# A change to a kernel

A Trainium2 kernel in Tile for eight cores. Each change is traced through the code before it is run; then its result is given, and at the end why.

## The inputs

From the reference program:

~~~python
kernel_name = 'mk_cond_seq_d1_seqx_r4_0f0baf'
~~~

The reference program's inputs, by name, type and shape, before any split over the cores:

~~~text
x: bfloat16 [2, 1024, 288]
cond_1152: bfloat16 [2, 288]
L0_cond_Wq: bfloat16 [288, 288]
L0_cond_Wk: bfloat16 [288, 288]
L0_cond_Wv: bfloat16 [288, 288]
L0_cond_Wp: bfloat16 [288, 288]
L0_cond_bp: bfloat16 [288]
L0_cond_W1: bfloat16 [288, 1152]
L0_cond_b1: bfloat16 [1152]
L0_cond_W2: bfloat16 [1152, 288]
L0_cond_b2: bfloat16 [288]
L0_cond_Wa: bfloat16 [288, 1728]
L0_cond_ba: bfloat16 [1728]
~~~

## The kernel

This version passes the check below.

~~~python
from contextlib import ExitStack
import numpy as np
import ml_dtypes
import concourse.bass as bass
from concourse import mybir
from concourse.libnrt import (
    PhysicalAddress,
    get_dma_mask_from_physical,
    logical_to_physical_core_id,
)
BF = mybir.dt.bfloat16
F32 = mybir.dt.float32
ACT = mybir.ActivationFunctionType
ALU = mybir.AluOpType
POOL = mybir.EngineType.Pool
BRANCHING = [
    mybir.EngineType.PE,
    mybir.EngineType.Activation,
    mybir.EngineType.DVE,
    mybir.EngineType.Pool,
]
RL_MIN, RL_MAX = 1e-20, 1e25
T, D, H, HD, HID = 1024, 288, 16, 18, 1152
VW = HD + 1
NC3 = 3
CW = 96
EPS = 1e-6
SCALE = 1.0 / float(np.sqrt(HD))
GROUP = [list(range(8))]
def _diagonal_unit(m0, q0):
    return [
        (m0, q0, 128, 0),
        (m0 + 1, q0 + 32, 96, 128),
        (m0 + 3, q0 + 96, 32, 224),
        (m0 + 2, q0 + 64, 64, 256),
    ]
UNITS = {
    "A": _diagonal_unit(0, 0),
    "B1": [(m, 128, 128, 128 * m) for m in range(4)],
    "B2": _diagonal_unit(4, 128),
}
UCOLS = {"A": 320, "B1": 512, "B2": 320}
def input_shard_spec():
    return {
        "x": ("core_a", None, None),
        "cond_1152": ("core_a", None),
    }
def _constants():
    ident = np.eye(128, dtype=np.float32)
    sel = np.zeros((128, 4), np.float32)
    for h in range(4):
        sel[32 * h + HD, h] = 1.0
    base = np.concatenate([ident, sel], axis=1).astype(ml_dtypes.bfloat16)
    p = np.arange(128)[:, None]
    c = np.arange(32)[None, :]
    masks = []
    for j in range(4):
        m = (4 * c + j >= 4 * (p % 32) + p // 32).astype(np.float32)
        masks.append(np.tile(m, (1, 4)))
    return base, np.stack(masks).astype(ml_dtypes.bfloat16)
def heads_view(w, off, n=4):
    a = w[:, off : off + 32]
    return bass.AP(a.tensor, a.offset, [a.ap[0], (HD, n), (1, 32)])
def kernel(tc, ins, outs):
    nc = tc.nc
    x = ins["x"]
    out = outs[0]
    base_np, masks_np = _constants()
    base_d = nc.inline_tensor(base_np, name="const_base")
    masks_d = nc.inline_tensor(masks_np, name="const_masks")
    W = lambda k: ins["L0_cond_" + k]
    with tc.sbuf_pool(name="sb", bufs=1) as sb, tc.sbuf_pool(
        name="wk", bufs=2
    ) as wk, tc.manual_schedule():
        front = ExitStack()
        ps_f = front.enter_context(tc.psum_pool(name="ps_f", bufs=8, reuse_waits="tile"))
        def fmisc(shape, dt, nm):
            return ps_f.tile(shape, dt, name=nm, tag="f")
        ccol = sb.tile([CW, NC3], BF, name="ccol")
        nc.scalar.dma_start(
            out=ccol[:], in_=ins["cond_1152"][0, :].rearrange("(c p) -> p c", p=CW)
        )
        base = sb.tile([128, 132], BF, name="base")
        nc.gpsimd.dma_start(out=base[:], in_=base_d[:, :])
        ident = base[:, 0:128]
        sel4 = base[:, 128:132]
        wa = sb.tile([CW + 1, NC3, 6 * D], BF, name="wa")
        wa_d = W("Wa").rearrange("(c p) n -> p c n", p=CW)
        pid = nc.sync.partition_id()
        j = pid % 4
        xin = sb.tile([128, 2, D], BF, name="xin")
        xr = x[0, :, :].rearrange("(i f) d -> i f d", f=4)
        nc.sync.dma_start(
            out=xin[:],
            in_=xr[:, bass.ds(j, 1), :].rearrange("(t p) o d -> p (t o) d", p=128),
        )
        nc.sync.dma_start(out=wa[0:CW, :, 0 : 2 * D], in_=wa_d[:, :, 0 : 2 * D])
        nc.scalar.dma_start(
            out=wa[CW : CW + 1, 2, :], in_=W("ba").rearrange("(o n) -> o n", o=1)
        )
        WPAD = NC3 * D + 16
        wqd = sb.tile([CW, WPAD], BF, name="wqd")
        wkd = sb.tile([CW, WPAD], BF, name="wkd")
        wv = sb.tile([CW, NC3, D], BF, name="wv")
        def load_qk(t, nm):
            nc.sync.dma_start(
                out=t[:, 0 : NC3 * D].rearrange("p (c n) -> p c n", c=NC3),
                in_=W(nm).rearrange("(c p) n -> p c n", p=CW),
            )
        load_qk(wkd, "Wk")
        nc.sync.dma_start(
            out=wa[0:CW, :, 3 * D : 5 * D], in_=wa_d[:, :, 3 * D : 5 * D]
        )
        nc.sync.dma_start(out=wv[:], in_=W("Wv").rearrange("(c p) n -> p c n", p=CW))
        load_qk(wqd, "Wq")
        for c0 in (2 * D, 5 * D):
            nc.sync.dma_start(out=wa[0:CW, :, c0 : c0 + D], in_=wa_d[:, :, c0 : c0 + D])
        mask = sb.tile([128, 4, 32], BF, name="mask")
        nc.sync.dma_start(
            out=mask[:].rearrange("p a b -> p (a b)"),
            in_=masks_d[bass.ds(j, 1), :, :].rearrange("o p c -> p (o c)"),
        )
        v_all = sb.tile([128, 8 * H * VW + 16], BF, name="v_all")
        nc.vector.memset(v_all[:, 8 * H * VW :], 0.0)
        zz = sb.tile([128, 512], BF, name="zz")
        nc.vector.memset(zz[:].bitcast(F32), 0.0)
        warm = sb.tile([128, 1], F32, name="warm")
        nc.vector.memset(warm[:], 0.0)
        nc.scalar.activation(warm[:], warm[:], ACT.Tanh)
        vl = sb.tile([128, 2, H, VW], BF, name="vl")
        nc.vector.memset(vl[:], 1.0)
        wp = sb.tile([128, 4, D], BF, name="wp")
        nc.vector.memset(wp[:].rearrange("p a b -> p (a b)").bitcast(F32), 0.0)
        nc.vector.memset(wkd[:, NC3 * D :], 0.0)
        nc.vector.memset(wqd[:, NC3 * D :], 0.0)
        scol = sb.tile([CW + 1, NC3], BF, name="scol")
        nc.vector.memset(scol[CW : CW + 1, :], 1.0)
        xmt = [sb.tile([CW + 1, NC3, 128], BF, name=f"xmt{q}") for q in range(2)]
        for q in range(2):
            nc.vector.memset(xmt[q][CW : CW + 1, 2, :], 1.0)
        neghalf = sb.tile([128, 2], F32, name="neghalf")
        nc.gpsimd.memset(neghalf[:], -0.5)
        wp_d = W("Wp").rearrange("(g h d) n -> h d g n", g=4, h=4, d=HD)
        for h in range(4):
            nc.sync.dma_start(out=wp[32 * h : 32 * h + HD, :, :], in_=wp_d[h])
        bpb = sb.tile([128, D], BF, name="bpb")
        b2b = sb.tile([128, D], BF, name="b2b")
        nc.sync.dma_start(
            out=bpb[:], in_=W("bp").rearrange("(o n) -> o n", o=1).broadcast_to([128, D])
        )
        nc.sync.dma_start(
            out=b2b[:], in_=W("b2").rearrange("(o n) -> o n", o=1).broadcast_to([128, D])
        )
        w2 = sb.tile([128, 9, D], BF, name="w2")
        w1 = sb.tile([CW + 1, NC3, HID], BF, name="w1")
        kt_all = sb.tile([128, 2, 2, 4, 2, 128], BF, name="kt_all")
        nc.gpsimd.memset(
            kt_all[:].rearrange("p a b c d e -> p (a b c d e)").bitcast(F32), 0.0
        )
        gath = [sb.tile([128, 2, 4, D], BF, name=f"gath{q}") for q in range(2)]
        note = sb.tile([16, 2, 8, 32], BF, name="note")
        ktl = sb.tile([128, 2, 2, 2, 128], BF, name="ktl")
        qt = sb.tile([128, 4, 256], BF, name="qt")
        ol = [sb.tile([128, D], BF, name=f"ol{q}") for q in range(2)]
        def kk(c):
            return CW + 1 if c == 2 else CW
        def ln_stats(src, n, nm):
            st = wk.tile([128, n, 6], F32, name="st" + nm)
            mv = wk.tile([128, n, 2], F32, name="mv" + nm)
            rs = wk.tile([128, n], F32, name="rs" + nm)
            for t in range(n):
                nc.vector.bn_stats(st[:, t, :], src[:, t, :])
            for t in range(n):
                nc.vector.bn_aggr(mv[:, t, :], st[:, t, :])
            nc.vector.tensor_scalar_add(rs[:], mv[:, :, 1], EPS)
            nc.gpsimd.tensor_tensor(rs[:], rs[:], neghalf[:, 0:n], ALU.pow)
            return mv, rs
        def ln_apply(src, n, dst, mv, rs):
            for t in range(n):
                nc.vector.tensor_scalar(
                    dst[:, t, :], src[:, t, :], mv[:, t, 0:1], rs[:, t : t + 1],
                    ALU.subtract, ALU.mult,
                )
        def transpose_chunk(src, n, c, alloc):
            pt = alloc([CW, n * 128], BF, f"pt{c}")
            for t in range(n):
                nc.tensor.transpose(
                    pt[:, t * 128 : (t + 1) * 128],
                    src[:, t, c * CW : (c + 1) * CW],
                    ident,
                )
            return pt
        def modulate(pt, dst, mod, c, act=True):
            sc = mod[:, 3 + c : 4 + c]
            sh = mod[:, c : c + 1]
            if c == 1 and act:
                nc.scalar.activation(
                    dst[0:CW, c, :], pt[:], ACT.Identity, bias=sh, scale=sc
                )
            else:
                nc.vector.tensor_scalar(
                    dst[0:CW, c, :], pt[:], sc, sh, ALU.mult, ALU.add
                )
        def mod_cols(dst, o0, n, nm, alloc):
            pt = alloc([CW, n], F32, nm)
            for o in range(n):
                for c in range(NC3):
                    nc.tensor.matmul(
                        pt[:, o : o + 1],
                        lhsT=wa[0 : kk(c), c, (o0 + o) * CW : (o0 + o + 1) * CW],
                        rhs=scol[0 : kk(c), c : c + 1],
                        start=(c == 0),
                        stop=(c == 2),
                    )
            return dst, pt
        def mod_evacuate(dst, pt):
            nc.vector.tensor_copy(out=dst[:, 0:3], in_=pt[:, 0:3])
            nc.vector.tensor_scalar_add(dst[:, 3:6], pt[:, 3:6], 1.0)
        def keep_warm(n, pz):
            for _ in range(n):
                nc.tensor.matmul(
                    pz[:], lhsT=zz[:, 0:128], rhs=zz[:], start=True, stop=True
                )
        for count in (3, 2, 2, 1, 1, 1):
            keep_warm(count, fmisc([128, 512], F32, "pz"))
        with tc.collective(
            replica_groups=GROUP,
            shared_outs=[kt_all[:], v_all[:], gath[0][:], gath[1][:], note[:]],
            sems=12,
        ) as cc:
            th0 = sb.tile([CW, NC3], F32, name="th0")
            nc.scalar.activation(th0[:], ccol[:], ACT.Tanh, scale=0.5)
            nc.vector.tensor_scalar(th0[:], th0[:], 1.0, 0.5, ALU.add, ALU.mult)
            nc.vector.tensor_mul(scol[0:CW, :], th0[:], ccol[:])
            sbc = sb.tile([CW + 1, NC3, 128], BF, name="sbc")
            nc.vector.tensor_copy(
                out=sbc[:], in_=scol[:].unsqueeze(2).to_broadcast([CW + 1, NC3, 128])
            )
            mod1 = sb.tile([CW, 6], F32, name="mod1")
            xh = sb.tile([128, 2, D], BF, name="xh")
            mv, rs = ln_stats(xin, 2, "a")
            wkp = sb.tile([CW, NC3, 4, 128], BF, name="wkp")
            wqp = sb.tile([CW, NC3, 4, 128], BF, name="wqp")
            def widen(dst, src, chunks=range(NC3)):
                for c in chunks:
                    nc.vector.tensor_copy(
                        out=dst[:, c].rearrange("p g (h d) -> p (g h) d", d=32),
                        in_=heads_view(src, c * D, 16),
                    )
            widen(wkp, wkd, (0, 1))
            made = mod_cols(mod1, 0, 6, "pmod1", fmisc)
            ln_apply(xin, 2, xh, mv, rs)
            mod_evacuate(*made)
            widen(wkp, wkd, (2,))
            keep_warm(1, fmisc([128, 512], F32, "pz"))
            xm = sb.tile([CW, NC3, 256], BF, name="xm")
            pts = [transpose_chunk(xh, 2, c, fmisc) for c in range(NC3)]
            for c in range(NC3):
                modulate(pts[c], xm, mod1, c)
            mod2 = sb.tile([CW, 6], F32, name="mod2")
            made = mod_cols(mod2, 9, 6, "pmod2", fmisc)
            def project(w, g, dst, act, alloc=fmisc):
                ps = alloc([128, 256], F32, "pp")
                if len(dst.shape) == 3:
                    ev = ps[:].rearrange("p (a b) -> p a b", a=2)
                else:
                    ev = ps[:]
                for c in range(NC3):
                    nc.tensor.matmul(
                        ps[:], lhsT=w[:, c, g], rhs=xm[:, c, :],
                        start=(c == 0), stop=(c == 2),
                    )
                if act:
                    nc.scalar.copy(out=dst, in_=ev)
                else:
                    nc.vector.tensor_copy(out=dst, in_=ev)
            for g in range(2):
                project(wkp, g, ktl[:, :, 0, g], g == 1)
            mod_evacuate(*made)
            widen(wqp, wqd)
            for t in range(2):
                pv = fmisc([128, D], F32, "pv")
                for c in range(NC3):
                    nc.tensor.matmul(
                        pv[:],
                        lhsT=xm[:, c, t * 128 : (t + 1) * 128],
                        rhs=wv[:, c, :],
                        start=(c == 0),
                        stop=(c == 2),
                    )
                dst = vl[:, t, :, 0:HD]
                srcv = pv[:].rearrange("p (h d) -> p h d", d=HD)
                if t == 0:
                    nc.vector.tensor_copy(out=dst, in_=srcv)
                else:
                    nc.scalar.copy(out=dst, in_=srcv)
            for g in range(2):
                project(wqp, g, qt[:, g], g % 2 == 1)
            for g in range(2):
                project(wkp, 2 + g, ktl[:, :, 1, g], True)
            def phys(arm, rank):
                return logical_to_physical_core_id(
                    arm.logical - arm.logical % 8 + rank, arm.node_id_4, trn_type="TRN2"
                )
            def send_peers(arm, sem, pieces):
                r = arm.logical % 8
                ranks = [(r & 4) | ((r + 1 + k) & 3) for k in range(4)]
                for rk in ranks:
                    ph = phys(arm, rk)
                    pa = PhysicalAddress.from_phys(ph, node_id=arm.node_id_4)
                    cc.remote_dma_fused(
                        [
                            bass.RemoteDMATransfer(
                                dma_engine_mask=get_dma_mask_from_physical(
                                    int(arm) % 128, ph
                                ),
                                pieces=[
                                    (
                                        [bass.Src(src)],
                                        [
                                            bass.Dst(
                                                dst, rid=pa.rid, pnc=pa.pnc,
                                                write_sem=sem.sem,
                                            )
                                        ],
                                    )
                                    for src, dst in pieces
                                ],
                            )
                        ],
                        local_sem=cc.sems[7],
                    )
            def k_pieces(me, half, gp):
                return [
                    (
                        ktl[32 * h : 32 * h + HD, half, gp].rearrange("p a b -> p (a b)"),
                        kt_all[32 * h : 32 * h + HD, half, gp, me].rearrange(
                            "p a b -> p (a b)"
                        ),
                    )
                    for h in range(4)
                ]
            def v_piece(me, m):
                return (
                    vl[32 * (m % 4) : 32 * (m % 4) + 32, m // 4].rearrange(
                        "p h d -> p (h d)"
                    ),
                    v_all[32 * me : 32 * me + 32, m * H * VW : (m + 1) * H * VW],
                )
            for arm in tc.SwitchCoreId([POOL], n=128):
                me = arm.logical % 4
                send_peers(arm, cc.sems[0], k_pieces(me, 0, 0))
                send_peers(arm, cc.sems[1], [v_piece(me, m) for m in range(4)])
                send_peers(arm, cc.sems[2], k_pieces(me, 0, 1))
                send_peers(arm, cc.sems[3], k_pieces(me, 1, 0) + k_pieces(me, 1, 1))
                send_peers(arm, cc.sems[4], [v_piece(me, m) for m in range(4, 8)])
            nc.gpsimd.dma_start(out=w2[:], in_=W("W2").rearrange("(c p) n -> p c n", p=128))
            nc.gpsimd.dma_start(out=w1[0:CW], in_=W("W1").rearrange("(c p) n -> p c n", p=CW))
            nc.gpsimd.dma_start(
                out=w1[CW : CW + 1, 2, :], in_=W("b1").rearrange("(o n) -> o n", o=1)
            )
            HALF = 4 * H * VW
            cc.wait_inc(cc.sems[0], 64, acquire=[kt_all[:, 0, 0]])
            cc.wait_inc(cc.sems[1], 64, acquire=[v_all[:, 0:HALF]])
            cc.wait_inc(cc.sems[2], 64, acquire=[kt_all[:, 0, 1]])
            cc.wait_inc(cc.sems[3], 64, acquire=[kt_all[:, 1]])
            cc.wait_inc(cc.sems[4], 64, acquire=[v_all[:, HALF:]])
            kt = sb.tile([128, 2, 2, 8, 4, 32], BF, name="kt")
            def reorder(gp, half):
                for g2 in range(2):
                    m0 = 4 * half
                    nc.vector.tensor_copy(
                        out=kt[:, gp, g2, m0 : m0 + 4].rearrange("p m j i -> p j m i"),
                        in_=kt_all[:, half, gp, :, g2].rearrange(
                            "p j (m i) -> p j m i", m=4
                        ),
                    )
            reorder(0, 0)
            front.close()
            attn = ExitStack()
            ps_s = attn.enter_context(
                tc.psum_pool(name="ps_s", bufs=3, reuse_waits="tile")
            )
            ps_c = attn.enter_context(
                tc.psum_pool(name="ps_c", bufs=1, reuse_waits="tile")
            )
            ps_m = attn.enter_context(
                tc.psum_pool(name="ps_m", bufs=1, reuse_waits="tile")
            )
            def misc(shape, dt, nm):
                return ps_m.tile(shape, dt, name=nm, tag="misc")
            def big(shape, dt, nm):
                return ps_s.tile(shape, dt, name=nm, tag="s")
            wps = sb.tile([128, 4, D], BF, name="wps")
            xb = sb.tile([128, 2, D], F32, name="xb")
            b2g = sb.tile([128, D], F32, name="b2g")
            w2s = sb.tile([128, 9, D], BF, name="w2s")
            gh = sb.tile([128, D], BF, name="gh")
            def gate(col, nm):
                pg = misc([128, D], F32, nm)
                for c in range(NC3):
                    nc.tensor.matmul(
                        pg[:],
                        lhsT=sbc[0 : kk(c), c, :],
                        rhs=wa[0 : kk(c), c, col : col + D],
                        start=(c == 0),
                        stop=(c == 2),
                    )
                return pg
            def gated_weights():
                p1 = gate(2 * D, "g_msa")
                yield
                g1 = sb.tile([128, D], BF, name="g1")
                nc.vector.tensor_copy(out=g1[:], in_=p1[:])
                bg = sb.tile([128, D], F32, name="bg")
                nc.gpsimd.tensor_mul(bg[:], g1[:], bpb[:])
                nc.gpsimd.tensor_add(
                    xb[:], xin[:], bg[:].unsqueeze(1).to_broadcast([128, 2, D])
                )
                cc.wait_inc(
                    cc.sems[7], 20 * 16, acquire_for_writing=[ktl[:], vl[:]],
                    block_collective=True,
                )
                nc.gpsimd.tensor_mul(
                    wps[:], wp[:], g1[:].unsqueeze(1).to_broadcast([128, 4, D])
                )
                yield
                p2 = gate(5 * D, "g_mlp")
                yield
                g2 = sb.tile([128, D], BF, name="g2")
                nc.vector.tensor_copy(out=g2[:], in_=p2[:])
                nc.gpsimd.tensor_scalar_mul(gh[:], g2[:], 0.5)
                nc.gpsimd.tensor_mul(b2g[:], g2[:], b2b[:])
                yield
            def scores(kind, g):
                s = [big([128, 2, 512], F32, f"s{i}") for i in range(2)]
                for m, q0, n, off in UNITS[kind]:
                    for h4 in range(4):
                        r0 = 32 * h4
                        nc.tensor.matmul(
                            s[h4 // 2][:, h4 % 2, off : off + n],
                            lhsT=kt[r0 : r0 + HD, g // 2, g % 2, m].rearrange(
                                "p j i -> p (j i)"
                            ),
                            rhs=qt[r0 : r0 + HD, g, q0 : q0 + n],
                            start=True,
                            stop=True,
                        )
                return s
            def expo(kind, s, p):
                ncol = UCOLS[kind]
                nc.scalar.activation(p[:, :, 0:ncol], s[:, :, 0:ncol], ACT.Exp, scale=SCALE)
            def causal(kind, p):
                if kind != "B1":
                    v = p[:, :, 0:384].rearrange("p h (b c) -> p h b c", c=128)[..., 0:32]
                    m_ = mask[:, 0:3, :].unsqueeze(1)
                    nc.vector.tensor_mul(v, v, m_.to_broadcast([128, 4, 3, 32]))
                    v = p[:, :, 224:256]
                    m_ = mask[:, 0, :].unsqueeze(1)
                    nc.vector.tensor_mul(v, v, m_.to_broadcast([128, 4, 32]))
            def context(kind, g, p, ctx):
                for i, (m, q0, n, off) in enumerate(UNITS[kind]):
                    for h4 in range(4):
                        h = 4 * g + h4
                        c0 = g * 128 + q0 % 128
                        nc.tensor.matmul(
                            ctx[32 * h4 : 32 * h4 + 32, c0 : c0 + n],
                            lhsT=v_all[:, (m * H + h) * VW : (m * H + h) * VW + 32],
                            rhs=p[:, h4, off : off + n],
                            start=(i == 0 and kind != "B2"),
                            stop=False,
                            skip_group_check=True,
                            tile_position=(0, 32 * h4),
                        )
            def add_zeros(g, count, ctx):
                done = 0
                while done < count:
                    n = min(4 - g, count - done)
                    c0 = g * 128
                    nc.tensor.matmul(
                        ctx[0:32, c0 : c0 + 128 * n],
                        lhsT=zz[:, 0:32],
                        rhs=zz[:, 0 : 128 * n],
                        start=False,
                        stop=False,
                        skip_group_check=True,
                        tile_position=(0, 0),
                    )
                    done += n
            o_again = sb.tile([128, D], BF, name="o_again")
            ok = sb.tile([128, 32], BF, name="ok")
            flag = sb.tile([1, 1], mybir.dt.int32, name="flag")
            total = sb.tile([1, 1], F32, name="total")
            ones = sb.tile([128, 1], BF, name="ones")
            nc.gpsimd.memset(ones[:], 1.0)
            rl_all = sb.tile([128, 32], F32, name="rl_all")
            low = sb.tile([128, 32], BF, name="low")
            high = sb.tile([128, 32], BF, name="high")
            def check_sums():
                nc.gpsimd.tensor_scalar(low[:], rl_all[:], RL_MIN, None, ALU.is_ge)
                nc.gpsimd.tensor_scalar(high[:], rl_all[:], RL_MAX, None, ALU.is_le)
                nc.gpsimd.tensor_mul(ok[:], low[:], high[:])
            def normalize(parts, cn, ctx, alloc, first):
                gs = sum(parts, [])
                n = len(gs)
                cs = wk.tile([128, n, 128], BF, name="cs")
                for part in parts:
                    i, k = part[0] - gs[0], len(part)
                    nc.vector.tensor_copy(
                        out=cs[:, i : i + k].rearrange("p g q -> p (g q)"),
                        in_=ctx[:, part[0] * 128 : (part[0] + k) * 128],
                    )
                    yield
                pl = alloc([128, 4 * n], F32, "pl")
                for i in range(n):
                    nc.tensor.matmul(
                        pl[:, 4 * i : 4 * i + 4], lhsT=cs[:, i], rhs=sel4,
                        start=True, stop=True,
                    )
                yield
                rl = rl_all[:, first : first + 4 * n]
                nc.vector.reciprocal(rl, pl[:])
                rb = wk.tile([128, n, 4, 32], BF, name="rb")
                nc.vector.tensor_copy(
                    out=rb[:].rearrange("p n h r -> p (n h) r"),
                    in_=rl.unsqueeze(2).to_broadcast([128, 4 * n, 32]),
                )
                yield
                pb = alloc([128, n, 128], F32, "pb")
                for i in range(n):
                    nc.tensor.matmul(
                        pb[:, i], lhsT=rb[:, i].rearrange("p a b -> p (a b)"), rhs=ident,
                        start=True, stop=True,
                    )
                yield
                nc.vector.tensor_mul(cn[:, gs[0] : gs[0] + n, :], cs[:], pb[:])
                yield
            def tail_tiles(q):
                t = lambda nm, shape, dt: sb.tile(shape, dt, name=f"{nm}_{q}")
                return dict(
                    x1=t("x1", [128, 1, D], F32),
                    x2=t("x2", [128, 1, D], BF),
                    x1b=t("x1b", [128, D], F32),
                    u=t("u", [128, 9, 128], BF),
                    tt=[t(f"tt{k}", [128, 384], F32) for k in range(3)],
                )
            tiles_of = [tail_tiles(q) for q in range(2)]
            def tail(qb, cn, banks, again=False):
                po = banks("po", [128, D], F32)
                for g in range(3):
                    nc.tensor.matmul(
                        po[:], lhsT=cn[:, g, :], rhs=wps[:, g, :],
                        start=(g == 0), stop=False,
                    )
                if qb == 1:
                    yield
                nc.tensor.matmul(
                    po[:], lhsT=cn[:, 3, :], rhs=wps[:, 3, :], start=False, stop=True
                )
                yield
                x1, x2, x1b, u, tts = (
                    tiles_of[qb][nm] for nm in ("x1", "x2", "x1b", "u", "tt")
                )
                nc.vector.tensor_add(x1[:, 0, :], po[:], xb[:, qb, :])
                mv, rs = ln_stats(x1, 1, "m")
                nc.gpsimd.tensor_add(x1b[:], x1[:, 0, :], b2g[:])
                if qb == 0 and not again:
                    for c3 in range(2):
                        nc.gpsimd.tensor_mul(
                            w2s[:, 3 * c3 : 3 * c3 + 3],
                            w2[:, 3 * c3 : 3 * c3 + 3],
                            gh[:].unsqueeze(1).to_broadcast([128, 3, D]),
                        )
                yield
                ln_apply(x1, 1, x2, mv, rs)
                yield
                xm = xmt[qb]
                pts = banks("pt", [CW, NC3, 128], BF)
                for c in range(NC3):
                    transpose_chunk(x2, 1, c, lambda s_, d_, n_: pts[c])
                yield
                for c in range(NC3):
                    modulate(pts[c], xm, mod2, c, act=(qb == 1))
                yield
                def hidden(k):
                    ph = banks(f"ph{k}", [128, 384], F32)
                    for c in range(NC3):
                        for c3 in range(3):
                            c9 = 3 * k + c3
                            nc.tensor.matmul(
                                ph[:, c3 * 128 : (c3 + 1) * 128],
                                lhsT=w1[0 : kk(c), c, c9 * 128 : (c9 + 1) * 128],
                                rhs=xm[0 : kk(c), c, :],
                                start=(c == 0 and c3 == 0),
                                stop=(c == 2),
                                skip_group_check=True,
                            )
                    tt = tts[k]
                    nc.scalar.activation(tt[:], ph[:], ACT.Tanh, scale=0.5)
                    return ph, tt
                def gated(k, ph, tt):
                    nc.vector.scalar_tensor_tensor(
                        u[:, 3 * k : 3 * k + 3, :].rearrange("p a b -> p (a b)"),
                        tt[:],
                        1.0,
                        ph[:],
                        ALU.add,
                        ALU.mult,
                    )
                def project_down(c9s):
                    for c9 in c9s:
                        nc.tensor.matmul(
                            pw[:], lhsT=u[:, c9, :], rhs=w2s[:, c9, :],
                            start=(c9 == 0), stop=(c9 == 8),
                        )
                h0 = hidden(0)
                yield
                h1 = hidden(1)
                yield
                gated(0, *h0)
                yield
                if qb == 0:
                    gated(1, *h1)
                    yield
                h2 = hidden(2)
                if qb == 1:
                    gated(1, *h1)
                yield
                gated(2, *h2)
                yield
                pw = banks("pw", [128, D], F32)
                project_down(range(6))
                yield
                project_down(range(6, 9))
                yield
                if again:
                    nc.vector.tensor_add(o_again[:], pw[:], x1b[:])
                    nc.gpsimd.tensor_copy(out=ol[qb][:], in_=o_again[:])
                else:
                    nc.vector.tensor_add(ol[qb][:], pw[:], x1b[:])
                yield
            def recv(qb, r):
                return cc.sems[(5, 6)[r // 4] if qb == 0 else 8 + r // 2]
            def to_rank0(arm, dst, src, sem):
                ph = phys(arm, 0)
                pa = PhysicalAddress.from_phys(ph, node_id=arm.node_id_4)
                cc.remote_dma(
                    dst,
                    src,
                    remote_sem=sem,
                    pid=pa.pnc,
                    routing_id=pa.rid,
                    dma_engine_mask=get_dma_mask_from_physical(int(arm) % 128, ph),
                )
            def send_block(arm, qb):
                r = arm.logical % 8
                to_rank0(arm, gath[qb][:, r // 4, r % 4, :], ol[qb][:], recv(qb, r))
            def announce(arm, qb):
                r = arm.logical % 8
                to_rank0(arm, note[:, qb, r], zz[0:16, 0:32], recv(1, r))
            def store_block(qb):
                dst = out.rearrange("b (q p j) d -> q p b j d", q=2, p=128, j=4)[qb]
                if qb == 1:
                    nc.sync.dma_start(out=dst[:, 0, 0], in_=ol[1][:])
                parts = (
                    [(0, 0, 4), (1, 0, 4)],
                    [(0, 1, 2), (0, 2, 4), (1, 0, 2), (1, 2, 4)],
                )[qb]
                for b, i0, i1 in parts:
                    nc.sync.dma_start(
                        out=dst[:, b, i0:i1].rearrange("p j d -> p (j d)"),
                        in_=gath[qb][:, b, i0:i1].rearrange("p j d -> p (j d)"),
                    )
            work = [("A", g) for g in range(4)]
            for g in range(4):
                work += [("B1", g), ("B2", g)]
            PAD = [4, 4, 8, 8, 0, 8, 8, 8, 8, 3, 0, 0]
            n = len(work)
            cn = [sb.tile([128, 4, 128], BF, name=f"cn{q}") for q in range(2)]
            def shared(nm, shape, dt):
                if nm == "ph1":
                    return big([128, 2, 512], dt, nm)[:, 0, 0:384]
                if nm == "pw":
                    return ps_c.tile(shape, dt, name=nm, tag="ctx")
                t = misc(shape, dt, nm)
                return [t[:, c] for c in range(NC3)] if nm == "pt" else t
            def idle(count, ps):
                for _ in range(count):
                    nc.tensor.matmul(
                        ps, lhsT=zz[:, 0:128], rhs=zz[:, 0:256], start=True, stop=True
                    )
            def begin(k):
                kind, g = work[k]
                p = wk.tile([128, 4, 512], BF, name="p", bufs=3)
                s = scores(kind, g)
                for i in range(2):
                    expo(kind, s[i], p[:, 2 * i : 2 * i + 2])
                return p
            ctx = [ps_c.tile([128, 512], F32, name="ctx_a", tag="ctx"), None]
            p_of = {0: begin(0)}
            project(wqp, 2, qt[:, 2], False, misc)
            gates_done = gated_weights()
            def mask_probs(k):
                causal(work[k][0], p_of[k])
            def attend(k):
                kind, g = work[k]
                qb = 0 if kind == "A" else 1
                if k == 4:
                    ctx[1] = ps_c.tile([128, 512], F32, name="ctx_b", tag="ctx")
                context(kind, g, p_of.pop(k), ctx[qb])
                add_zeros(g, PAD[k], ctx[qb])
            def advance(gen):
                try:
                    next(gen)
                    return True
                except StopIteration:
                    return False
            norm0 = normalize([[0, 1], [2, 3]], cn[0], ctx[0], misc, 0)
            tail0 = tail(0, cn[0], shared)
            on_pe = {5: norm0, 6: norm0, 7: tail0, 9: tail0}
            on_dve = {2: norm0, 4: norm0, 5: norm0, 6: norm0, 7: tail0, 8: tail0, 9: tail0}
            for k in range(n):
                if k + 1 < n:
                    p_of[k + 1] = begin(k + 1)
                if k > 0:
                    attend(k - 1)
                if k in on_pe:
                    next(on_pe[k])
                if k == 5:
                    add_zeros(0, 8, ctx[1])
                if k == 0:
                    reorder(1, 0)
                if k == n - 1:
                    norm_b = normalize([[0, 1, 2]], cn[1], ctx[1], big, 16)
                    next(norm_b)
                mask_probs(k)
                if k == 3:
                    reorder(0, 1)
                if k == 4:
                    reorder(1, 1)
                if k in on_dve:
                    next(on_dve[k])
                if k == 0:
                    project(wqp, 3, qt[:, 3], False, misc)
                if k in (1, 4):
                    advance(gates_done)
                    advance(gates_done)
            def for_last_group(shape, dt, nm):
                if nm == "pb":
                    return ps_c.tile(shape, dt, name=nm, tag="ctx")
                return big(shape, dt, nm)
            next(tail0)
            next(norm_b)
            next(norm_b)
            attend(n - 1)
            next(tail0)
            norm_c = normalize([[3]], cn[1], ctx[1], for_last_group, 28)
            next(norm_c)
            next(tail0)
            next(norm_c)
            next(norm_b)
            idle(3, ctx[1][:, 0:256])
            next(norm_c)
            next(norm_c)
            bank = [big([128, 2, 512], F32, f"last{i}") for i in range(3)]
            bank = [bank[1], bank[0], bank[2]]
            last_banks = {
                "po": bank[0][:, 0, 0:D],
                "pt": [
                    t_[0:CW, 0:64].bitcast(BF)
                    for t_ in (bank[0][:, 1], bank[1][:, 0], bank[2][:, 0])
                ],
                "pw": bank[1][:, 1, 0:D],
                "ph1": bank[0][:, 1, 0:384],
                "ph2": bank[2][:, 1, 0:384],
            }
            def last_bank(nm, shape, dt):
                return last_banks[nm] if nm in last_banks else misc(shape, dt, nm)
            allowed = sb.tile([128, 4, 128], BF, name="allowed")
            negative = sb.tile([128, 512], F32, name="negative")
            sm = sb.tile([128, 1024], F32, name="sm")
            top = sb.tile([128, 1], F32, name="top")
            pe = sb.tile([128, 1024], BF, name="pe")
            pet = sb.tile([128, 8, 128], BF, name="pet")
            rsum = sb.tile([128, 1], F32, name="rsum")
            o_all = sb.tile([128, 4, 4, 32], BF, name="o_all")
            def attention_again():
                nc.vector.memset(allowed[:], 0.0)
                nc.vector.memset(o_all[:], 0.0)
                for m in range(4):
                    nc.vector.tensor_copy(
                        out=allowed[:, m, 32 * m : 32 * m + 32], in_=mask[:, 0, :]
                    )
                    if m < 3:
                        nc.vector.memset(allowed[:, m, 32 * m + 32 :], 1.0)
                flip = bank[0][:, 0].bitcast(BF)[:, 0:512]
                for m in range(4):
                    nc.tensor.transpose(
                        flip[:, 128 * m : 128 * m + 128], allowed[:, m], ident
                    )
                nc.vector.tensor_scalar(
                    negative[:], flip, 1.0, 1e30, ALU.subtract, ALU.mult
                )
                for qb in range(2):
                    keys = 4 * (qb + 1)
                    for h in range(H):
                        g, h4 = h // 4, h % 4
                        r0 = 32 * h4
                        for half in range(qb + 1):
                            ps = bank[half][:, 0]
                            nc.tensor.matmul(
                                ps,
                                lhsT=qt[r0 : r0 + HD, g, 128 * qb : 128 * qb + 128],
                                rhs=kt[
                                    r0 : r0 + HD, g // 2, g % 2, 4 * half : 4 * half + 4
                                ].rearrange("p m j i -> p (m j i)"),
                                start=True,
                                stop=True,
                            )
                            dst = sm[:, 512 * half : 512 * half + 512]
                            if half == qb:
                                nc.vector.tensor_add(dst, ps, negative[:])
                            else:
                                nc.vector.tensor_copy(out=dst, in_=ps)
                        nc.vector.reduce_max(
                            top[:], sm[:, 0 : 128 * keys], axis=mybir.AxisListType.X
                        )
                        nc.vector.tensor_scalar_mul(top[:], top[:], -SCALE)
                        nc.scalar.activation(
                            pe[:, 0 : 128 * keys], sm[:, 0 : 128 * keys], ACT.Exp,
                            bias=top[:, 0:1], scale=SCALE,
                        )
                        pt = bank[2][:, 0].bitcast(BF)
                        for m in range(keys):
                            nc.tensor.transpose(
                                pt[:, 128 * m : 128 * m + 128],
                                pe[:, 128 * m : 128 * m + 128],
                                ident,
                            )
                        nc.vector.tensor_copy(
                            out=pet[:, 0:keys].rearrange("p m q -> p (m q)"),
                            in_=pt[:, 0 : 128 * keys],
                        )
                        pc = bank[1][:, 1, 0:VW]
                        for m in range(keys):
                            c0 = (m * H + h) * VW
                            nc.tensor.matmul(
                                pc, lhsT=pet[:, m], rhs=v_all[:, c0 : c0 + VW],
                                start=(m == 0), stop=(m == keys - 1),
                            )
                        nc.vector.reciprocal(rsum[:], pc[:, HD : HD + 1])
                        nc.vector.tensor_scalar_mul(
                            o_all[:, g, h4, 0:HD], pc[:, 0:HD], rsum[:, 0:1]
                        )
                    for g in range(4):
                        flip = bank[0][:, 1].bitcast(BF)[:, 0:128]
                        nc.tensor.transpose(
                            flip, o_all[:, g].rearrange("p h d -> p (h d)"), ident
                        )
                        nc.vector.tensor_copy(out=cn[qb][:, g], in_=flip)
                    redo_banks = dict(last_banks)
                    redo_banks["ph0"] = bank[2][:, 0, 0:384]
                    redo = tail(qb, cn[qb], lambda nm, shape, dt: redo_banks[nm], True)
                    while advance(redo):
                        pass
            last = tail(1, cn[1], last_bank)
            next(norm_b)
            next(last)
            next(norm_c)
            check_sums()
            nc.gpsimd.tensor_mul(
                w2s[:, 6:9], w2[:, 6:9], gh[:].unsqueeze(1).to_broadcast([128, 3, D])
            )
            next(last)
            next(tail0)
            next(tail0)
            count = bank[2][0:1, 0, 0:32]
            nc.tensor.matmul(count, lhsT=ones[:], rhs=ok[:], start=True, stop=True)
            next(last)
            nc.vector.reduce_sum(total[:], count, axis=mybir.AxisListType.X)
            next(tail0)
            nc.vector.tensor_scalar(flag[:], total[:], 128.0 * 32 - 0.5, None, ALU.is_gt)
            next(tail0)
            next(last)
            next(tail0)
            next(last)
            next(last)
            next(tail0)
            why = "a flag of 0 or 1 made above"
            plain_pool = nc.values_load(
                flag[0:1, 0:1], engines=[POOL], skip_runtime_bounds_check_because=why
            )
            for arm in tc.SwitchCoreId([POOL], n=128):
                with tc.If(plain_pool != 0):
                    announce(arm, 0)
                    send_block(arm, 0)
            while advance(last):
                pass
            plain = nc.values_load(
                flag[0:1, 0:1], engines=BRANCHING, skip_runtime_bounds_check_because=why
            )
            with tc.If(plain == 0):
                attention_again()
            for arm in tc.SwitchCoreId([POOL], n=128):
                with tc.If(plain_pool == 0):
                    announce(arm, 0)
                    send_block(arm, 0)
                if arm.logical % 8 != 0:
                    announce(arm, 1)
                    send_block(arm, 1)
                if arm.logical % 8 == 0:
                    for b in range(2):
                        cc.wait_inc(
                            recv(0, 4 * b), 4 * (16, 8)[b], acquire=[gath[0][:, b]]
                        )
                    for r in (0, 2, 4, 6):
                        b, i = r // 4, r % 4
                        messages = 6 if r > 0 else 4
                        cc.wait_inc(
                            recv(1, r),
                            messages * (16, 8)[b],
                            acquire=[
                                gath[1][:, b, max(i, 1 - b) : i + 2],
                                note[:, :, r : r + 2],
                            ],
                        )
            with tc.If(pid == 0):
                for qb in range(2):
                    store_block(qb)
            attn.close()
~~~

## The check

Each version is built for the chip and then run in the instruction-level simulator with its race detector on. The run must end, and the outputs must be finite and agree with the reference within bounds. A version can fail by a data race, a semaphore race, a deadlock, NaN or inf, wrong values, a read of memory that it has not written, or a refusal by the build. The simulator fills memory that was never written with NaN and refuses most reads of bytes that still belong to an earlier tile. Tile gives a tile its slot at its first write; tiles of one tag take their slots in the order in which the code first writes them, while other ready work may be reordered; a deadlock over slots is found when the kernel is built.

## Change 1, to the kernel above

~~~diff
--- before.py
+++ after.py
@@ -296,8 +296,7 @@
                     nc.scalar.copy(out=dst, in_=srcv)
             for g in range(2):
                 project(wqp, g, qt[:, g], g % 2 == 1)
-            for g in range(2):
-                project(wkp, 2 + g, ktl[:, :, 1, g], True)
+            project(wkp, 2, ktl[:, :, 1, 0], True)
             def phys(arm, rank):
                 return logical_to_physical_core_id(
                     arm.logical - arm.logical % 8 + rank, arm.node_id_4, trn_type="TRN2"
@@ -352,19 +351,6 @@
                 send_peers(arm, cc.sems[0], k_pieces(me, 0, 0))
                 send_peers(arm, cc.sems[1], [v_piece(me, m) for m in range(4)])
                 send_peers(arm, cc.sems[2], k_pieces(me, 0, 1))
-                send_peers(arm, cc.sems[3], k_pieces(me, 1, 0) + k_pieces(me, 1, 1))
-                send_peers(arm, cc.sems[4], [v_piece(me, m) for m in range(4, 8)])
-            nc.gpsimd.dma_start(out=w2[:], in_=W("W2").rearrange("(c p) n -> p c n", p=128))
-            nc.gpsimd.dma_start(out=w1[0:CW], in_=W("W1").rearrange("(c p) n -> p c n", p=CW))
-            nc.gpsimd.dma_start(
-                out=w1[CW : CW + 1, 2, :], in_=W("b1").rearrange("(o n) -> o n", o=1)
-            )
-            HALF = 4 * H * VW
-            cc.wait_inc(cc.sems[0], 64, acquire=[kt_all[:, 0, 0]])
-            cc.wait_inc(cc.sems[1], 64, acquire=[v_all[:, 0:HALF]])
-            cc.wait_inc(cc.sems[2], 64, acquire=[kt_all[:, 0, 1]])
-            cc.wait_inc(cc.sems[3], 64, acquire=[kt_all[:, 1]])
-            cc.wait_inc(cc.sems[4], 64, acquire=[v_all[:, HALF:]])
             kt = sb.tile([128, 2, 2, 8, 4, 32], BF, name="kt")
             def reorder(gp, half):
                 for g2 in range(2):
@@ -375,7 +361,23 @@
                             "p j (m i) -> p j m i", m=4
                         ),
                     )
+            cc.wait_inc(cc.sems[0], 64, acquire=[kt_all[:, 0, 0]])
             reorder(0, 0)
+            project(wkp, 3, ktl[:, :, 1, 1], False)
+            for arm in tc.SwitchCoreId([POOL], n=128):
+                me = arm.logical % 4
+                send_peers(arm, cc.sems[3], k_pieces(me, 1, 0) + k_pieces(me, 1, 1))
+                send_peers(arm, cc.sems[4], [v_piece(me, m) for m in range(4, 8)])
+            nc.gpsimd.dma_start(out=w2[:], in_=W("W2").rearrange("(c p) n -> p c n", p=128))
+            nc.gpsimd.dma_start(out=w1[0:CW], in_=W("W1").rearrange("(c p) n -> p c n", p=CW))
+            nc.gpsimd.dma_start(
+                out=w1[CW : CW + 1, 2, :], in_=W("b1").rearrange("(o n) -> o n", o=1)
+            )
+            HALF = 4 * H * VW
+            cc.wait_inc(cc.sems[1], 64, acquire=[v_all[:, 0:HALF]])
+            cc.wait_inc(cc.sems[2], 64, acquire=[kt_all[:, 0, 1]])
+            cc.wait_inc(cc.sems[3], 64, acquire=[kt_all[:, 1]])
+            cc.wait_inc(cc.sems[4], 64, acquire=[v_all[:, HALF:]])
             front.close()
             attn = ExitStack()
             ps_s = attn.enter_context(
~~~

### Trace

1. Hunks in order.
 - Hunk 1: the loop `for g in range(2): project(wkp, 2 + g, ktl[:, :, 1, g], True)` becomes `project(wkp, 2, ktl[:, :, 1, 0], True)`; it touches `ktl`, tag "f" of `ps_f` and ScalarE.
 - Hunk 2: the sends on `cc.sems[3]` and `cc.sems[4]`, the loads of `w2` and `w1`, `HALF` and five `cc.wait_inc` calls leave their place.
 - Hunk 3: the wait on `cc.sems[0]` goes just before `reorder(0, 0)`. After it come `project(wkp, 3, ktl[:, :, 1, 1], False)`, evacuated on VectorE, a second `SwitchCoreId` block with the two sends, the loads and the other four waits.

2. Shapes for hunk 1. `ktl` is `[128, 2, 2, 2, 128]`, read as partition, half, gp, g2, column. `project(wkp, g, ktl[:, :, 0, g], ...)` for g = 0, 1 fills gp 0, g2 0 and 1, both halves. The changed line fills gp 1, g2 0, both halves. The region gp 1, g2 1 is left to `project(wkp, 3, ...)`. Its `dst.shape` has length 3, so `ev` is `[128, 2, 128]` and matches. A VectorE copy from PSUM to bf16 SBUF is legal.

3. PSUM slot for the moved projection: it allocates through `fmisc` while `front.close()` is still below it, so `ps_f` is open. Tag "f" has 8 slots, and the preceding tile of that tag is the "pp" of projection 2. The order of tag-"f" first writes is unchanged, since nothing else allocates "f" between the old and new places. That closes.

4. Can the moved wait make a cycle between cores? Each core issues the sends for sems 0, 1 and 2 in the first Pool block, before the wait on `cc.sems[0]`. Four peers each send one message of 16, so 64 is reached without anything from the second block. The sends on sems 3 and 4 come after that wait on every core and need only local data. The waits on 3 and 4 follow both sends in the text. No cycle appears.

5. Is `reorder(0, 0)` covered? It reads `kt_all[:, 0, 0, :, g2]` for g2 = 0, 1; the wait just above acquires `kt_all[:, 0, 0]`. Later `reorder(1, 0)` reads `kt_all[:, 0, 1]`, acquired from `cc.sems[2]` before `front.close()`. The other reorders read half 1, acquired from `cc.sems[3]`. Waits still precede their readers.

6. Which bytes does each send read, and who wrote them? The first block keeps three sends.
 - `k_pieces(me, 0, 0)` reads `ktl[32*h : 32*h+18, 0, 0]`, both g2: written by projections 0 and 1.
 - `v_piece(me, m)` for m = 0..3 reads `vl[..., 0]`: written at t = 0, with the 1.0 column from the memset.
 - `k_pieces(me, 0, 1)` reads `ktl[32*h : 32*h+HD, half, gp].rearrange("p a b -> p (a b)")` with half 0, gp 1. The `a` axis is g2, so 256 columns go out: 128 of g2 0 and 128 of g2 1.

7. Does anything write `ktl[:, 0, 1, 1]` before that third send? No memset names `ktl`; only `kt_all` gets one. The sole writer is `project(wkp, 3, ktl[:, :, 1, 1], False)`, now placed below the first Pool block, the wait and `reorder(0, 0)`. In the text the send precedes the write, so dependency tracking cannot supply a producer. For h = 0 rows 0–17, h = 1 rows 32–49, h = 3 rows 96–113, columns 128–255 of the source are never-written bytes, on every core and to all four peers. The simulator holds NaN there.

8. Second consequence at the same place: the later VectorE write goes into bytes that the send on `cc.sems[2]` reads. The release for local reads is `cc.wait_inc(cc.sems[7], 20 * 16, acquire_for_writing=[ktl[:], vl[:]], ...)`, which comes much later in `gated_weights`. `cc.sems[0]` counts incoming messages from peers and says nothing of this core's own outgoing reads. The Trainium skill's DMA page says that ordering a DMA means waiting for its full completion count, so this write may also race with the read. Whether the builder adds an order here is not in the printed lines.

9. Remaining moves. The second block reads `k_pieces(me, 1, 0)`, `k_pieces(me, 1, 1)` and `vl[..., 1]`; projection 3 writes half 1, g2 1 above it, so these are covered. The number of sends stays 5 × 4 = 20, agreeing with `20 * 16`. `w1` and `w2` are still loaded before `tail`.

10. If the stale send were let through, `reorder(1, 0)` would read the NaN on the way to `kt[:, 1, 1, 0:4]`, the part that `scores` with g = 3 reads. So NaN is a later symptom, and the possible race of step 8 needs the write that follows the read. The read of unwritten `ktl[:, 0, 1, 1]` by the send on `cc.sems[2]` is met first and holds on every schedule that keeps program order. Forecast: failure by a read of never-written memory.

Verdict before the run: it reads memory that it has not written, or goes out of bounds (chance of passing: 3 in 100).

### Result

The version read memory that it had not written, or went out of bounds.

~~~text
concourse.bass_interp.WorkerFailure: Worker process crashed during simulation: 1 (exit code 1), 2 (exit code 1), 6 (exit code 1)
Worker 1 raised RuntimeError: Attempt to read data for sbuf tensor ktl_163 (id: 31) accessed memory that's partially uninitialized
(The other workers' errors are in this exception's `raised`, and on stderr.)
~~~

## Trying a fix

Step 7 found this fault: the uninitialized part of `ktl_163` is half 0, gp 1, g2 1, read by the send on `cc.sems[2]`. That send must follow `project(wkp, 3, ...)`. Moving it into the second block keeps the projection late and also removes step 8's later write.

~~~diff
--- before.py
+++ after.py
@@ -351,5 +351,4 @@
                 send_peers(arm, cc.sems[0], k_pieces(me, 0, 0))
                 send_peers(arm, cc.sems[1], [v_piece(me, m) for m in range(4)])
-                send_peers(arm, cc.sems[2], k_pieces(me, 0, 1))
             kt = sb.tile([128, 2, 2, 8, 4, 32], BF, name="kt")
             def reorder(gp, half):
@@ -367,4 +366,5 @@
             for arm in tc.SwitchCoreId([POOL], n=128):
                 me = arm.logical % 4
+                send_peers(arm, cc.sems[2], k_pieces(me, 0, 1))
                 send_peers(arm, cc.sems[3], k_pieces(me, 1, 0) + k_pieces(me, 1, 1))
                 send_peers(arm, cc.sems[4], [v_piece(me, m) for m in range(4, 8)])
~~~

Every source of `ktl` is now written before its send. The first block reads only gp 0 of `ktl`, so projection 3 writes other bytes. `cc.sems[0]` still gets 64 from the first block, and 2 + 3 groups of 4 sends keep 20 * 16 on `cc.sems[7]`. A pass is likely; the remaining risk is a build rule or an order hidden by the first fault. Chance of passing: 88 in 100.

The patched version passed the check.

The run confirms that the send on `cc.sems[2]` needed its source written first; the patched version was not run on a chip. The patch cures the fault and keeps the late projection 3. It also ties this send to the count on `cc.sems[0]`. The `cc.wait_inc` itself holds no engine, but the send needs projection 3's VectorE copy, which the code places behind `reorder(0, 0)` on the same engine, and that reorder reads what the count covers. Placing `project(wkp, 3, ...)` above the first block should also mend it, but would take back the late projection.

## Why change 1 failed

The deciding rule is the check's: a send like these, by `cc.remote_dma_fused`, is a read of its source, and such a read of unwritten memory fails. That the writer comes after the send is the order of the code. In the passing kernel the loop `for g in range(2)` had written both g2 halves before any send.

The results on a chip could be harmed (not run): nothing printed makes the send wait for projection 3, so it could carry stale bytes as keys for g = 3, half 0. `attention_again` reads the same `kt`, so the fallback would not recover them.

The trace in hindsight. The forecast was right, by the right cause; step 7 decided it.

Step 7's "to all four peers" is false, as is "Four peers" in step 4: `((r + 1 + k) & 3)` for k = 0 to 3 reaches three peers and the core itself. The count of four messages, and so 64, stands. Step 8's "incoming messages from peers" has the same slip, since one of the four messages on `cc.sems[0]` is the core's own; that count still says nothing of the reads by the send on `cc.sems[2]`. The `vl[..., 0]` and `vl[..., 1]` of steps 6 and 9 should read `vl[:, 0]` and `vl[:, 1]`. Step 7's list of rows leaves out h = 2, rows 64–81, which are unwritten in the same way.

Step 8's possible race was left to unseen builder behaviour, and the message does not settle it. The patched version lacks it: the sends that read gp 1 now follow projection 3, and the earlier ones read gp 0 or `vl`. The passing run supports step 4's finding of no cycle, for the patched order.

To carry over. When part of a producer moves below a send or another reader, expand the slice that is read over every axis that it covers, flattened or not, and check that each part is written earlier in the code.
